# A change to a kernel

A Trainium2 kernel in Tile. Each change is traced through the code before it is run; then its result is given, and at the end why.

## The inputs

The reference program's inputs, by name, type and shape:

~~~text
x: float32 [8, 112, 512]
ctx_512: float32 [8, 375, 128]
L0_attn_Wq: float32 [512, 512]
L0_attn_bq: float32 [512]
L0_attn_Wk: float32 [512, 512]
L0_attn_bk: float32 [512]
L0_attn_Wv: float32 [512, 512]
L0_attn_bv: float32 [512]
L0_attn_Wo: float32 [512, 512]
L0_attn_bo: float32 [512]
L0_xattn_Wq: float32 [512, 512]
L0_xattn_Wkv_expand: float32 [1024, 128]
L0_xattn_Wout: float32 [512, 512]
L0_ffn_w_gating: float32 [2, 512, 2048]
L0_ffn_w_linear: float32 [2048, 512]
~~~

## The kernel

This version passes the check below.

~~~python
from contextlib import ExitStack
import concourse.bass as bass
import concourse.tile as tile
from concourse import bass_utils, mybir
from concourse.masks import make_identity
from concourse._compat import with_exitstack
F32 = mybir.dt.float32
FR = mybir.dt.float32r
BF = mybir.dt.bfloat16
F8 = mybir.dt.float8e4
I32 = mybir.dt.int32
AF = mybir.ActivationFunctionType
ALU = mybir.AluOpType
PSUM = bass.MemoryType.PSUM
B = 8
S = 112
D = 512
H = 16
DH = 32
NC_ = 4
GB = 4
NG = B // GB
GT = GB * S
HID = 2048
NH = HID // 128
SCALE = 1.0 / 32.0 ** 0.5
NEG = -1.0e30
BIG = 3.0e38
EPS = 1e-5
@with_exitstack
def kernel_body(
    ctx: ExitStack,
    tc: tile.TileContext,
    x, ctxT, Wq, bq, bqs, Wk, bk, bks, Wv, bv, Wo, bo,
    xWqT, WkvT, WoutT, wgat, wlin, cosT, sinT, cmask, out,
):
    nc = tc.nc
    const = ctx.enter_context(tc.tile_pool(name="const", bufs=1))
    wpool = ctx.enter_context(tc.tile_pool(name="w", bufs=1))
    wst = ctx.enter_context(tc.tile_pool(name="wst", bufs=2))
    act = ctx.enter_context(tc.tile_pool(name="act", bufs=1))
    sb = ctx.enter_context(tc.tile_pool(name="sb", bufs=2))
    small = ctx.enter_context(tc.tile_pool(name="small", bufs=4))
    p_s = ctx.enter_context(tc.tile_pool(name="p_s", bufs=1, space=PSUM))
    p_m = ctx.enter_context(tc.tile_pool(name="p_m", bufs=4, space=PSUM))
    ident = const.tile([128, 128], F32, name="ident")
    make_identity(nc, ident)
    x_sb = act.tile([S, B, D], F32, name="x_sb")
    for b in range(B):
        nc.sync.dma_start(out=x_sb[:, b, :], in_=x[b])
    def load_split(name, src, shape, bufs_tag, bufs):
        hi = wpool.tile(shape, FR, tag=bufs_tag + "h", name=name + "h", bufs=bufs)
        lo = wpool.tile(shape, FR, tag=bufs_tag + "l", name=name + "l", bufs=bufs)
        nc.gpsimd.dma_start(out=hi, in_=src)
        for c in range(4):
            st = wst.tile([128, 512], F32, tag="wst", name=name + f"s{c}")
            if len(shape) == 3:
                hs, ls, ss = hi[:, c, :], lo[:, c, :], src[:, c, :]
            else:
                w = shape[1] // 4
                sl = slice(c * w, (c + 1) * w)
                hs, ls, ss = hi[:, sl], lo[:, sl], src[:, sl]
                st = st[:, :w]
            nc.sync.dma_start(out=st, in_=ss)
            nc.vector.tensor_tensor(ls, st, hs.bitcast(F32), ALU.subtract)
        return hi, lo
    def wload(name, w):
        return load_split(name, w.rearrange("(c p) n -> p c n", p=128), [128, 4, 512], "w", 4)
    def col4(name, v):
        t = const.tile([128, 4], F32, name=name)
        nc.sync.dma_start(out=t, in_=v.rearrange("(c p) -> p c", p=128), allow_slow_non_contiguous=True)
        return t
    wq = wload("wq", Wq)
    wk = wload("wk", Wk)
    cos = const.tile([128, S], F32, name="cos")
    nc.sync.dma_start(out=cos, in_=cosT)
    sin = const.tile([128, S], F32, name="sin")
    nc.sync.dma_start(out=sin, in_=sinT)
    mask = const.tile([S, S], F32, name="mask")
    nc.sync.dma_start(out=mask, in_=cmask)
    bq_t = col4("bq_t", bq)
    bqs_t = col4("bqs_t", bqs)
    bk_t = col4("bk_t", bk)
    bks_t = col4("bks_t", bks)
    bv_t = const.tile([S, D], F32, name="bv_t")
    nc.sync.dma_start(out=bv_t, in_=bv.rearrange("(o n) -> o n", o=1).broadcast_to([S, D]))
    bo_t = const.tile([S, D], F32, name="bo_t")
    nc.sync.dma_start(out=bo_t, in_=bo.rearrange("(o n) -> o n", o=1).broadcast_to([S, D]))
    wv = wload("wv", Wv)
    wo = wload("wo", Wo)
    def layernorm(b, name):
        xb = x_sb[:, b, :]
        st = small.tile([S, 6], F32, tag="st", name=f"st{name}")
        nc.vector.bn_stats(st, xb)
        mv = small.tile([S, 2], F32, tag="mv", name=f"mv{name}")
        nc.vector.bn_aggr(mv, st)
        v = small.tile([S, 1], F32, tag="v", name=f"v{name}")
        nc.vector.tensor_scalar(v, mv[:, 1:2], EPS, None, ALU.add)
        sh = small.tile([S, 1], I32, tag="sh", name=f"sh{name}")
        nc.vector.tensor_scalar(sh, v.bitcast(I32), 1, None, ALU.logical_shift_right)
        yi = small.tile([S, 1], I32, tag="yi", name=f"yi{name}")
        nc.vector.tensor_scalar(yi, sh, -1.0, float(0x5F3759DF), ALU.mult, ALU.add)
        y = yi.bitcast(F32)
        for i in range(3):
            t = small.tile([S, 1], F32, tag="nt", name=f"nt{name}{i}")
            nc.vector.scalar_tensor_tensor(t, y, v, y, ALU.mult, ALU.mult)
            u = small.tile([S, 1], F32, tag="nu", name=f"nu{name}{i}")
            nc.vector.tensor_scalar(u, t, -0.5, 1.5, ALU.mult, ALU.add)
            y2 = small.tile([S, 1], F32, tag="ny", name=f"ny{name}{i}")
            nc.vector.tensor_tensor(y2, y, u, ALU.mult)
            y = y2
        xn = sb.tile([S, D], F32, tag="xn", name=f"xn{name}")
        nc.vector.tensor_scalar(xn, xb, mv[:, 0:1], y, ALU.subtract, ALU.mult)
        ps = p_m.tile([128, 4, S], F32, tag="m", name=f"lt{name}")
        for c in range(4):
            nc.tensor.transpose(ps[:, c, :], xn[:, c * 128 : (c + 1) * 128], ident[:S, :S])
        return ps
    def split_evac(hi, lo, src):
        nc.scalar.copy(hi, src)
        nc.vector.tensor_tensor(lo, src, hi.bitcast(F32), ALU.subtract)
    def mm3(ps, pairs):
        n = len(pairs) * 3
        i = 0
        for (lh, ll), (rh, rl) in pairs:
            for a, r in ((lh, rh), (lh, rl), (ll, rh)):
                nc.tensor.matmul(out=ps, lhsT=a, rhs=r, start=(i == 0), stop=(i == n - 1))
                i += 1
    def xnT_tiles(g, name):
        hi = act.tile([128, 4, GT], FR, tag="xnh", name=f"xh{name}{g}")
        lo = act.tile([128, 4, GT], FR, tag="xnl", name=f"xl{name}{g}")
        return hi, lo
    def proj_fm(w, xn, m, name):
        ps = p_m.tile([128, GT], F32, tag="m", name=name)
        mm3(ps, [((w[0][:, c, m * 128 : (m + 1) * 128], w[1][:, c, m * 128 : (m + 1) * 128]),
                  (xn[0][:, c, :], xn[1][:, c, :])) for c in range(4)])
        return ps
    cosb = cos.unsqueeze(1).broadcast_to([128, GB, S])
    sinb = sin.unsqueeze(1).broadcast_to([128, GB, S])
    swap = [i ^ 1 for i in range(32)]
    def rope_evac(dst, ps, b1, b2, name):
        psv = ps.rearrange("p (b s) -> p b s", b=GB)
        dv = dst.rearrange("p (b s) -> p b s", b=GB)
        sh = sb.tile([128, GB, S], F32, tag="rsh", name=f"rsh{name}")
        nc.vector.stream_shuffle(sh.rearrange("p b s -> p (b s)"), ps, swap)
        nc.vector.scalar_tensor_tensor(dv, psv, b1, cosb, ALU.add, ALU.mult)
        t2 = sb.tile([128, GB, S], F32, tag="rt2", name=f"rt2{name}")
        nc.vector.scalar_tensor_tensor(t2, sh, b2, sinb, ALU.add, ALU.mult)
        nc.vector.tensor_tensor(dv, dv, t2, ALU.add)
    s_ps = p_s.tile([S, 4, 512], F32, name="s_ps")
    def attention(q, k, v, boff, bi, name):
        ts = slice(boff * S, (boff + 1) * S)
        nm = small.tile([S, H], F32, tag="nm", name=f"nm{name}")
        l = small.tile([S, H], F32, tag="l", name=f"l{name}")
        av = p_m.tile([128, 4, S], F32, tag="m", name=f"av{name}")
        for c in range(4):
            sm = sb.tile([S, 4, S], F32, tag="sm", name=f"sm{name}{c}", bufs=2)
            for r in range(4):
                rs = slice(r * 32, (r + 1) * 32)
                nc.tensor.matmul(out=s_ps[:, r, c * S : (c + 1) * S], lhsT=q[rs, c, ts], rhs=k[rs, c, ts],
                                 start=True, stop=True)
            for r in range(4):
                h = c * 4 + r
                nc.vector.tensor_tensor_reduce(
                    sm[:, r, :], s_ps[:, r, c * S : (c + 1) * S], mask, -SCALE, BIG,
                    ALU.add, ALU.min, nm[:, h : h + 1])
                nc.scalar.activation(sm[:, r, :], sm[:, r, :], AF.Exp, bias=nm[:, h : h + 1],
                                     scale=-1.0, accum_out=l[:, h : h + 1])
            pt = p_m.tile([S, 4, S], F32, tag="m", name=f"pt{name}{c}")
            for r in range(4):
                nc.tensor.transpose(pt[:, r, :], sm[:, r, :], ident[:S, :S])
            pts = sb.tile([S, 4, S], F32, tag="pts", name=f"pts{name}{c}", bufs=2)
            if c % 2 == 0:
                nc.scalar.copy(pts, pt)
            else:
                nc.vector.tensor_copy(pts, pt)
            for r in range(4):
                h = c * 4 + r
                nc.tensor.matmul(out=av[r * 32 : (r + 1) * 32, c, :], lhsT=v[:, h * 32 : (h + 1) * 32],
                                 rhs=pts[:, r, :], start=True, stop=True)
        rl = small.tile([S, H], F32, tag="rl", name=f"rl{name}")
        nc.vector.reciprocal(rl, l)
        rb = p_m.tile([128, 4, S], F32, tag="m", name=f"rb{name}")
        rlx = sb.tile([S, H, DH], F32, tag="rlx", name=f"rlx{name}", bufs=1)
        nc.gpsimd.tensor_copy(rlx, rl.unsqueeze(2).broadcast_to([S, H, DH]))
        for c in range(4):
            nc.tensor.transpose(rb[:, c, :], rlx[:, c * 4 : c * 4 + 4, :].rearrange("p h d -> p (h d)"), ident[:S, :S])
        rbs = sb.tile([128, 4, S], F32, tag="rbs", name=f"rbs{name}")
        nc.scalar.copy(rbs, rb)
        ot = rbs
        nc.vector.tensor_tensor(ot, av, rbs, ALU.mult)
        oh = sb.tile([128, 4, S], FR, tag="oh", name=f"oh{name}")
        ol = sb.tile([128, 4, S], FR, tag="ol", name=f"ol{name}")
        split_evac(oh, ol, ot)
        return oh, ol
    def out_proj(w, o, b, name):
        ps = p_m.tile([S, D], F32, tag="m", name=name)
        mm3(ps, [((o[0][:, c, :], o[1][:, c, :]), (w[0][:, c, :], w[1][:, c, :])) for c in range(4)])
        nc.vector.tensor_tensor(x_sb[:, b, :], ps, x_sb[:, b, :], ALU.add)
    def ln_group(g, name):
        xn = xnT_tiles(g, name)
        for j in range(GB):
            ps = layernorm(g * GB + j, f"{name}{g}_{j}")
            sl = slice(j * S, (j + 1) * S)
            split_evac(xn[0][:, :, sl], xn[1][:, :, sl], ps)
        return xn
    def qk_tiles(g, name):
        q = act.tile([128, 4, GT], F32, tag="q", name=f"q{name}{g}", bufs=1)
        k = act.tile([128, 4, GT], F32, tag="k", name=f"k{name}{g}", bufs=1)
        return q, k
    qkv = []
    for g in range(NG):
        xn = ln_group(g, "a")
        q, k = qk_tiles(g, "a")
        for m in range(4):
            rope_evac(q[:, m, :], proj_fm(wq, xn, m, f"pq{g}{m}"), bq_t[:, m : m + 1], bqs_t[:, m : m + 1], f"q{g}{m}")
            rope_evac(k[:, m, :], proj_fm(wk, xn, m, f"pk{g}{m}"), bk_t[:, m : m + 1], bks_t[:, m : m + 1], f"k{g}{m}")
        vs = []
        for j in range(GB):
            ps = p_m.tile([S, D], F32, tag="m", name=f"pv{g}{j}")
            sl = slice(j * S, (j + 1) * S)
            mm3(ps, [((xn[0][:, c, sl], xn[1][:, c, sl]), (wv[0][:, c, :], wv[1][:, c, :])) for c in range(4)])
            v = act.tile([S, D], F32, tag="v", name=f"v{g}{j}", bufs=4)
            nc.vector.tensor_tensor(v, ps, bv_t, ALU.add)
            vs.append(v)
            b = g * GB + j
            nc.gpsimd.tensor_tensor(x_sb[:, b, :], x_sb[:, b, :], bo_t, ALU.add)
        for j in range(GB):
            b = g * GB + j
            o = attention(q, k, vs[j], j, b, f"a{b}")
            out_proj(wo, o, b, f"po{b}")
    wxq = wload("wxq", xWqT)
    wkv = load_split("wkv", WkvT, [128, 1024], "wkv", 1)
    wxo = wload("wxo", WoutT)
    ch = act.tile([128, GT], FR, tag="ch", name="ch", bufs=1)
    cl = act.tile([128, GT], FR, tag="cl", name="cl", bufs=1)
    for g in range(NG):
        cf = sb.tile([128, GT], F32, tag="cf", name=f"cf{g}", bufs=1)
        for t, eng in ((ch, nc.gpsimd), (cf, nc.sync)):
            eng.dma_start(out=t.rearrange("p (b s) -> p b s", b=GB),
                          in_=ctxT[:, g * GB : (g + 1) * GB, 0:S])
        nc.vector.tensor_tensor(cl, cf, ch.bitcast(F32), ALU.subtract)
        q, k = qk_tiles(g, "x")
        for m in range(4):
            ps = p_m.tile([128, GT], F32, tag="m", name=f"xk{g}{m}")
            sl = slice(m * 128, (m + 1) * 128)
            mm3(ps, [((wkv[0][:, sl], wkv[1][:, sl]), (ch, cl))])
            nc.scalar.copy(k[:, m, :], ps)
        vs = []
        for j in range(GB):
            ps = p_m.tile([S, D], F32, tag="m", name=f"xv{g}{j}")
            sl = slice(j * S, (j + 1) * S)
            mm3(ps, [((ch[:, sl], cl[:, sl]), (wkv[0][:, 512:], wkv[1][:, 512:]))])
            v = act.tile([S, D], F32, tag="v", name=f"xvs{g}{j}", bufs=4)
            nc.scalar.copy(v, ps)
            vs.append(v)
        xn = ln_group(g, "x")
        for m in range(4):
            nc.scalar.copy(q[:, m, :], proj_fm(wxq, xn, m, f"xq{g}{m}"))
        for j in range(GB):
            b = g * GB + j
            o = attention(q, k, vs[j], j, b, f"x{b}")
            out_proj(wxo, o, b, f"xo{b}")
    wg = wpool.tile([128, 2, 4, HID], F8, tag="fwg", name="wg")
    for i in range(2):
        nc.gpsimd.dma_start(out=wg[:, i, :, :], in_=wgat[i].rearrange("(c p) n -> p c n", p=128))
    wl = wpool.tile([128, NH, D], F8, tag="fwl", name="wl")
    nc.gpsimd.dma_start(out=wl, in_=wlin.rearrange("(c p) n -> p c n", p=128))
    for g in range(NG):
        x8 = act.tile([128, 4, GT], F8, tag="x8", name=f"x8{g}")
        for j in range(GB):
            ps = layernorm(g * GB + j, f"f{g}_{j}")
            nc.vector.tensor_copy(x8[:, :, j * S : (j + 1) * S], ps, saturate=True)
        a8 = act.tile([128, NH, GT], F8, tag="q", name=f"a8{g}", bufs=1)
        for m in range(NH):
            ms = slice(m * 128, (m + 1) * 128)
            pss = []
            for i in range(2):
                ps = p_m.tile([128, GT], F32, tag="m", name=f"ff{g}{m}{i}")
                for c in range(4):
                    nc.tensor.matmul(out=ps, lhsT=wg[:, i, c, ms], rhs=x8[:, c, :], start=(c == 0), stop=(c == 3))
                pss.append(ps)
            gb = sb.tile([128, GT], BF, tag="gb", name=f"gb{g}{m}")
            nc.scalar.copy(gb, pss[0])
            gl = sb.tile([128, GT], BF, tag="gl", name=f"gl{g}{m}")
            nc.scalar.activation(gl, gb, AF.Gelu_apprx_tanh)
            fb = sb.tile([128, GT], BF, tag="fb", name=f"fb{g}{m}")
            nc.vector.tensor_copy(fb, pss[1])
            ab = sb.tile([128, GT], BF, tag="ab", name=f"ab{g}{m}")
            nc.vector.tensor_tensor(ab, gl, fb, ALU.mult)
            nc.vector.tensor_copy(a8[:, m, :], ab, saturate=True)
        for j in range(GB):
            b = g * GB + j
            ps = p_m.tile([S, D], F32, tag="m", name=f"fo{b}")
            for m in range(NH):
                nc.tensor.matmul(out=ps, lhsT=a8[:, m, j * S : (j + 1) * S], rhs=wl[:, m, :],
                                 start=(m == 0), stop=(m == NH - 1))
            ob = sb.tile([S, D], BF, tag="ob", name=f"ob{b}")
            nc.scalar.copy(ob, ps)
            nc.vector.tensor_tensor(x_sb[:, b, :], x_sb[:, b, :], ob, ALU.add)
            nc.sync.dma_start(out=out[b], in_=x_sb[:, b, :])
_NAMES = ["x", "ctxT", "Wq", "bq", "bqs", "Wk", "bk", "bks", "Wv", "bv", "Wo", "bo",
          "xWqT", "WkvT", "WoutT", "wgat", "wlin", "cosT", "sinT", "cmask"]
def kernel(**inputs):
    import numpy as np
    import concourse.bacc as _bacc
    import concourse.tile as _tile
    from concourse.bass_utils import run_bass_kernel_spmd as _run
    pos = np.arange(S, dtype=np.float32)[None, :]
    exps = -np.arange(0, DH, 2, dtype=np.float32) / np.float32(DH)
    thetas = np.repeat(np.power(np.float32(10000.0), exps).astype(np.float32), 2)
    ang = (thetas[:, None] * pos).astype(np.float32)
    cosT = np.tile(np.cos(ang), (4, 1)).astype(np.float32)
    sgn = np.where(np.arange(DH) % 2 == 0, -1.0, 1.0).astype(np.float32)[:, None]
    sinT = np.tile(np.sin(ang) * sgn, (4, 1)).astype(np.float32)
    cmask = np.where(np.arange(S)[None, :] > np.arange(S)[:, None], NEG, 0.0).astype(np.float32)
    pair = np.arange(D) ^ 1
    i = {k: np.asarray(v) for k, v in inputs.items()}
    vals = {
        "x": i["x"],
        "ctxT": i["ctx_512"].transpose(2, 0, 1),
        "Wq": i["L0_attn_Wq"], "bq": i["L0_attn_bq"], "bqs": i["L0_attn_bq"][pair],
        "Wk": i["L0_attn_Wk"], "bk": i["L0_attn_bk"], "bks": i["L0_attn_bk"][pair],
        "Wv": i["L0_attn_Wv"], "bv": i["L0_attn_bv"], "Wo": i["L0_attn_Wo"], "bo": i["L0_attn_bo"],
        "xWqT": i["L0_xattn_Wq"].T, "WkvT": i["L0_xattn_Wkv_expand"].T, "WoutT": i["L0_xattn_Wout"].T,
        "wgat": i["L0_ffn_w_gating"], "wlin": i["L0_ffn_w_linear"],
        "cosT": cosT, "sinT": sinT, "cmask": cmask,
    }
    nc = _bacc.Bacc("TRN2", target_bir_lowering=False, num_devices=1)
    arrays, args = {}, []
    for n in _NAMES:
        a = np.ascontiguousarray(vals[n])
        arrays[f"in_{n}_dram"] = a
        args.append(nc.dram_tensor(f"in_{n}_dram", a.shape, mybir.dt.from_np(a.dtype), kind="ExternalInput").ap())
    args.append(nc.dram_tensor("out_0_dram", (B, S, D), F32, kind="ExternalOutput").ap())
    with _tile.TileContext(nc) as tc:
        kernel_body(tc, *args)
    r = _run(nc, [arrays], core_ids=[0])
    return r.results[0]["out_0_dram"]
~~~

## The check

Each version is built for the chip and then run in the instruction-level simulator with its race detector on. The run must end, and the outputs must be finite and agree with the reference within bounds. A version can fail by a data race, a semaphore race, a deadlock, NaN or inf, wrong values, a read of memory that it has not written, or a refusal by the build. The simulator fills memory that was never written with NaN and refuses most reads of bytes that still belong to an earlier tile. Tile gives a tile its slot at its first write; tiles of one tag take their slots in the order in which the code first writes them, while other ready work may be reordered; a deadlock over slots is found when the kernel is built.

## Change 1, to the kernel above

~~~diff
--- before.py
+++ after.py
@@ -17,7 +17,6 @@
 D = 512
 H = 16
 DH = 32
-NC_ = 4
 GB = 4
 NG = B // GB
 GT = GB * S
@@ -27,75 +26,74 @@
 NEG = -1.0e30
 BIG = 3.0e38
 EPS = 1e-5
+LT = 2
+LA = 3
 @with_exitstack
 def kernel_body(
     ctx: ExitStack,
     tc: tile.TileContext,
-    x, ctxT, Wq, bq, bqs, Wk, bk, bks, Wv, bv, Wo, bo,
+    x, ctxT, Wq, bq, Wk, bk, Wv, bv, Wo, bo,
     xWqT, WkvT, WoutT, wgat, wlin, cosT, sinT, cmask, out,
 ):
     nc = tc.nc
     const = ctx.enter_context(tc.tile_pool(name="const", bufs=1))
     wpool = ctx.enter_context(tc.tile_pool(name="w", bufs=1))
-    wst = ctx.enter_context(tc.tile_pool(name="wst", bufs=2))
     act = ctx.enter_context(tc.tile_pool(name="act", bufs=1))
     sb = ctx.enter_context(tc.tile_pool(name="sb", bufs=2))
     small = ctx.enter_context(tc.tile_pool(name="small", bufs=4))
-    p_s = ctx.enter_context(tc.tile_pool(name="p_s", bufs=1, space=PSUM))
-    p_m = ctx.enter_context(tc.tile_pool(name="p_m", bufs=4, space=PSUM))
+    p_s = ctx.enter_context(tc.tile_pool(name="p_s", bufs=3, space=PSUM))
+    p_t = ctx.enter_context(tc.tile_pool(name="p_t", bufs=2, space=PSUM))
+    p_av = ctx.enter_context(tc.tile_pool(name="p_av", bufs=1, space=PSUM))
+    p_m = ctx.enter_context(tc.tile_pool(name="p_m", bufs=2, space=PSUM))
     ident = const.tile([128, 128], F32, name="ident")
     make_identity(nc, ident)
     x_sb = act.tile([S, B, D], F32, name="x_sb")
-    for b in range(B):
+    def load_x(b):
         nc.sync.dma_start(out=x_sb[:, b, :], in_=x[b])
-    def load_split(name, src, shape, bufs_tag, bufs):
-        hi = wpool.tile(shape, FR, tag=bufs_tag + "h", name=name + "h", bufs=bufs)
-        lo = wpool.tile(shape, FR, tag=bufs_tag + "l", name=name + "l", bufs=bufs)
-        nc.gpsimd.dma_start(out=hi, in_=src)
+    def split_w(hi, lo, src, name, eng, n):
+        st = sb.tile([128, 512], F32, tag="wst", name=name, bufs=3)
+        st = st[:, :n]
+        nc.sync.dma_start(out=st, in_=src)
+        nc.scalar.copy(hi, st)
+        eng.tensor_tensor(lo, st, hi.bitcast(F32), ALU.subtract)
+    def wload(name, w, engs):
+        hi = wpool.tile([128, 4, 512], FR, tag="wh", name=name + "h", bufs=4)
+        lo = wpool.tile([128, 4, 512], FR, tag="wl", name=name + "l", bufs=4)
         for c in range(4):
-            st = wst.tile([128, 512], F32, tag="wst", name=name + f"s{c}")
-            if len(shape) == 3:
-                hs, ls, ss = hi[:, c, :], lo[:, c, :], src[:, c, :]
-            else:
-                w = shape[1] // 4
-                sl = slice(c * w, (c + 1) * w)
-                hs, ls, ss = hi[:, sl], lo[:, sl], src[:, sl]
-                st = st[:, :w]
-            nc.sync.dma_start(out=st, in_=ss)
-            nc.vector.tensor_tensor(ls, st, hs.bitcast(F32), ALU.subtract)
+            split_w(hi[:, c, :], lo[:, c, :], w[c * 128 : (c + 1) * 128, :], f"{name}s{c}", engs[c % len(engs)], 512)
         return hi, lo
-    def wload(name, w):
-        return load_split(name, w.rearrange("(c p) n -> p c n", p=128), [128, 4, 512], "w", 4)
-    def col4(name, v):
-        t = const.tile([128, 4], F32, name=name)
-        nc.sync.dma_start(out=t, in_=v.rearrange("(c p) -> p c", p=128), allow_slow_non_contiguous=True)
+    V, G = nc.vector, nc.gpsimd
+    for b in range(GB):
+        load_x(b)
+    def constload(name, src, shape):
+        t = const.tile(shape, F32, name=name)
+        nc.scalar.dma_start(out=t, in_=src)
         return t
-    wq = wload("wq", Wq)
-    wk = wload("wk", Wk)
-    cos = const.tile([128, S], F32, name="cos")
-    nc.sync.dma_start(out=cos, in_=cosT)
-    sin = const.tile([128, S], F32, name="sin")
-    nc.sync.dma_start(out=sin, in_=sinT)
-    mask = const.tile([S, S], F32, name="mask")
-    nc.sync.dma_start(out=mask, in_=cmask)
-    bq_t = col4("bq_t", bq)
-    bqs_t = col4("bqs_t", bqs)
-    bk_t = col4("bk_t", bk)
-    bks_t = col4("bks_t", bks)
+    cos = constload("cos", cosT, [128, S])
+    sin = constload("sin", sinT, [128, S])
+    mask = constload("mask", cmask, [S, S])
+    bq_t = constload("bq_t", bq, [128, 4])
+    bk_t = constload("bk_t", bk, [128, 4])
+    wq = wload("wq", Wq, [V, G])
+    wk = wload("wk", Wk, [V, G])
     bv_t = const.tile([S, D], F32, name="bv_t")
-    nc.sync.dma_start(out=bv_t, in_=bv.rearrange("(o n) -> o n", o=1).broadcast_to([S, D]))
+    nc.scalar.dma_start(out=bv_t, in_=bv.rearrange("(o n) -> o n", o=1).broadcast_to([S, D]))
     bo_t = const.tile([S, D], F32, name="bo_t")
-    nc.sync.dma_start(out=bo_t, in_=bo.rearrange("(o n) -> o n", o=1).broadcast_to([S, D]))
-    wv = wload("wv", Wv)
-    wo = wload("wo", Wo)
-    def layernorm(b, name):
+    nc.scalar.dma_start(out=bo_t, in_=bo.rearrange("(o n) -> o n", o=1).broadcast_to([S, D]))
+    wv = wload("wv", Wv, [V, G])
+    for b in range(GB, B):
+        load_x(b)
+    W = {}
+    flags = set()
+    def ln_stats(b, name):
         xb = x_sb[:, b, :]
         st = small.tile([S, 6], F32, tag="st", name=f"st{name}")
         nc.vector.bn_stats(st, xb)
         mv = small.tile([S, 2], F32, tag="mv", name=f"mv{name}")
         nc.vector.bn_aggr(mv, st)
+        g = nc.gpsimd
         v = small.tile([S, 1], F32, tag="v", name=f"v{name}")
-        nc.vector.tensor_scalar(v, mv[:, 1:2], EPS, None, ALU.add)
+        g.tensor_scalar(v, mv[:, 1:2], EPS, None, ALU.add)
         sh = small.tile([S, 1], I32, tag="sh", name=f"sh{name}")
         nc.vector.tensor_scalar(sh, v.bitcast(I32), 1, None, ALU.logical_shift_right)
         yi = small.tile([S, 1], I32, tag="yi", name=f"yi{name}")
@@ -103,182 +101,167 @@
         y = yi.bitcast(F32)
         for i in range(3):
             t = small.tile([S, 1], F32, tag="nt", name=f"nt{name}{i}")
-            nc.vector.scalar_tensor_tensor(t, y, v, y, ALU.mult, ALU.mult)
+            g.tensor_tensor(t, y, y, ALU.mult)
+            t2 = small.tile([S, 1], F32, tag="nt2", name=f"nq{name}{i}")
+            g.tensor_tensor(t2, t, v, ALU.mult)
             u = small.tile([S, 1], F32, tag="nu", name=f"nu{name}{i}")
-            nc.vector.tensor_scalar(u, t, -0.5, 1.5, ALU.mult, ALU.add)
+            g.tensor_scalar(u, t2, -0.5, 1.5, ALU.mult, ALU.add)
             y2 = small.tile([S, 1], F32, tag="ny", name=f"ny{name}{i}")
-            nc.vector.tensor_tensor(y2, y, u, ALU.mult)
+            g.tensor_tensor(y2, y, u, ALU.mult)
             y = y2
-        xn = sb.tile([S, D], F32, tag="xn", name=f"xn{name}")
+        xn = sb.tile([S, D], F32, tag="xn", name=f"xn{name}", bufs=3)
         nc.vector.tensor_scalar(xn, xb, mv[:, 0:1], y, ALU.subtract, ALU.mult)
-        ps = p_m.tile([128, 4, S], F32, tag="m", name=f"lt{name}")
+        return xn
+    def ln_transpose(xn, name):
+        ps = p_m.tile([128, 512], F32, tag="m", name=f"lt{name}")
+        psv = ps[:, : 4 * S].rearrange("p (c s) -> p c s", c=4)
         for c in range(4):
-            nc.tensor.transpose(ps[:, c, :], xn[:, c * 128 : (c + 1) * 128], ident[:S, :S])
-        return ps
+            nc.tensor.transpose(psv[:, c, :], xn[:, c * 128 : (c + 1) * 128], ident[:S, :S])
+        return psv
     def split_evac(hi, lo, src):
         nc.scalar.copy(hi, src)
         nc.vector.tensor_tensor(lo, src, hi.bitcast(F32), ALU.subtract)
-    def mm3(ps, pairs):
+    def mm3(ps, pairs, cost):
         n = len(pairs) * 3
         i = 0
         for (lh, ll), (rh, rl) in pairs:
             for a, r in ((lh, rh), (lh, rl), (ll, rh)):
                 nc.tensor.matmul(out=ps, lhsT=a, rhs=r, start=(i == 0), stop=(i == n - 1))
                 i += 1
-    def xnT_tiles(g, name):
-        hi = act.tile([128, 4, GT], FR, tag="xnh", name=f"xh{name}{g}")
-        lo = act.tile([128, 4, GT], FR, tag="xnl", name=f"xl{name}{g}")
-        return hi, lo
+            yield 3 * cost
+    xn_t = {}
+    def xn_tiles(key):
+        if key not in xn_t:
+            hi = act.tile([128, 4, GT], FR, tag="xnh", name=f"xh{key[0]}{key[1]}", bufs=1)
+            lo = act.tile([128, 4, GT], FR, tag="xnl", name=f"xl{key[0]}{key[1]}", bufs=1)
+            xn_t[key] = (hi, lo)
+        return xn_t[key]
+    def ln_finish(kind, b, xn):
+        g, j = divmod(b, GB)
+        sl = slice(j * S, (j + 1) * S)
+        psv = ln_transpose(xn, f"{kind}{b}")
+        if kind == "f":
+            if ("f", g) not in xn_t:
+                xn_t["f", g] = act.tile([128, 4, GT], F8, tag="x8", name=f"x8{g}", bufs=2)
+            nc.vector.tensor_copy(xn_t["f", g][:, :, sl], psv, saturate=True)
+        else:
+            t = xn_tiles((kind, g))
+            split_evac(t[0][:, :, sl], t[1][:, :, sl], psv)
+        if j == GB - 1:
+            flags.add(("ln", kind, g))
     def proj_fm(w, xn, m, name):
-        ps = p_m.tile([128, GT], F32, tag="m", name=name)
-        mm3(ps, [((w[0][:, c, m * 128 : (m + 1) * 128], w[1][:, c, m * 128 : (m + 1) * 128]),
-                  (xn[0][:, c, :], xn[1][:, c, :])) for c in range(4)])
+        ps = p_m.tile([128, 512], F32, tag="m", name=name)[:, :GT]
+        ms = slice(m * 128, (m + 1) * 128)
+        yield from mm3(ps, [((w[0][:, c, ms], w[1][:, c, ms]), (xn[0][:, c, :], xn[1][:, c, :])) for c in range(4)], 187)
         return ps
     cosb = cos.unsqueeze(1).broadcast_to([128, GB, S])
     sinb = sin.unsqueeze(1).broadcast_to([128, GB, S])
-    swap = [i ^ 1 for i in range(32)]
-    def rope_evac(dst, ps, b1, b2, name):
-        psv = ps.rearrange("p (b s) -> p b s", b=GB)
-        dv = dst.rearrange("p (b s) -> p b s", b=GB)
-        sh = sb.tile([128, GB, S], F32, tag="rsh", name=f"rsh{name}")
-        nc.vector.stream_shuffle(sh.rearrange("p b s -> p (b s)"), ps, swap)
-        nc.vector.scalar_tensor_tensor(dv, psv, b1, cosb, ALU.add, ALU.mult)
-        t2 = sb.tile([128, GB, S], F32, tag="rt2", name=f"rt2{name}")
-        nc.vector.scalar_tensor_tensor(t2, sh, b2, sinb, ALU.add, ALU.mult)
-        nc.vector.tensor_tensor(dv, dv, t2, ALU.add)
-    s_ps = p_s.tile([S, 4, 512], F32, name="s_ps")
-    def attention(q, k, v, boff, bi, name):
-        ts = slice(boff * S, (boff + 1) * S)
-        nm = small.tile([S, H], F32, tag="nm", name=f"nm{name}")
-        l = small.tile([S, H], F32, tag="l", name=f"l{name}")
-        av = p_m.tile([128, 4, S], F32, tag="m", name=f"av{name}")
-        for c in range(4):
-            sm = sb.tile([S, 4, S], F32, tag="sm", name=f"sm{name}{c}", bufs=2)
-            for r in range(4):
-                rs = slice(r * 32, (r + 1) * 32)
-                nc.tensor.matmul(out=s_ps[:, r, c * S : (c + 1) * S], lhsT=q[rs, c, ts], rhs=k[rs, c, ts],
-                                 start=True, stop=True)
-            for r in range(4):
-                h = c * 4 + r
-                nc.vector.tensor_tensor_reduce(
-                    sm[:, r, :], s_ps[:, r, c * S : (c + 1) * S], mask, -SCALE, BIG,
-                    ALU.add, ALU.min, nm[:, h : h + 1])
-                nc.scalar.activation(sm[:, r, :], sm[:, r, :], AF.Exp, bias=nm[:, h : h + 1],
-                                     scale=-1.0, accum_out=l[:, h : h + 1])
-            pt = p_m.tile([S, 4, S], F32, tag="m", name=f"pt{name}{c}")
-            for r in range(4):
-                nc.tensor.transpose(pt[:, r, :], sm[:, r, :], ident[:S, :S])
-            pts = sb.tile([S, 4, S], F32, tag="pts", name=f"pts{name}{c}", bufs=2)
-            if c % 2 == 0:
-                nc.scalar.copy(pts, pt)
-            else:
-                nc.vector.tensor_copy(pts, pt)
-            for r in range(4):
-                h = c * 4 + r
-                nc.tensor.matmul(out=av[r * 32 : (r + 1) * 32, c, :], lhsT=v[:, h * 32 : (h + 1) * 32],
-                                 rhs=pts[:, r, :], start=True, stop=True)
-        rl = small.tile([S, H], F32, tag="rl", name=f"rl{name}")
-        nc.vector.reciprocal(rl, l)
-        rb = p_m.tile([128, 4, S], F32, tag="m", name=f"rb{name}")
-        rlx = sb.tile([S, H, DH], F32, tag="rlx", name=f"rlx{name}", bufs=1)
-        nc.gpsimd.tensor_copy(rlx, rl.unsqueeze(2).broadcast_to([S, H, DH]))
-        for c in range(4):
-            nc.tensor.transpose(rb[:, c, :], rlx[:, c * 4 : c * 4 + 4, :].rearrange("p h d -> p (h d)"), ident[:S, :S])
-        rbs = sb.tile([128, 4, S], F32, tag="rbs", name=f"rbs{name}")
-        nc.scalar.copy(rbs, rb)
-        ot = rbs
-        nc.vector.tensor_tensor(ot, av, rbs, ALU.mult)
-        oh = sb.tile([128, 4, S], FR, tag="oh", name=f"oh{name}")
-        ol = sb.tile([128, 4, S], FR, tag="ol", name=f"ol{name}")
-        split_evac(oh, ol, ot)
-        return oh, ol
-    def out_proj(w, o, b, name):
-        ps = p_m.tile([S, D], F32, tag="m", name=name)
-        mm3(ps, [((o[0][:, c, :], o[1][:, c, :]), (w[0][:, c, :], w[1][:, c, :])) for c in range(4)])
-        nc.vector.tensor_tensor(x_sb[:, b, :], ps, x_sb[:, b, :], ALU.add)
-    def ln_group(g, name):
-        xn = xnT_tiles(g, name)
-        for j in range(GB):
-            ps = layernorm(g * GB + j, f"{name}{g}_{j}")
-            sl = slice(j * S, (j + 1) * S)
-            split_evac(xn[0][:, :, sl], xn[1][:, :, sl], ps)
-        return xn
-    def qk_tiles(g, name):
-        q = act.tile([128, 4, GT], F32, tag="q", name=f"q{name}{g}", bufs=1)
-        k = act.tile([128, 4, GT], F32, tag="k", name=f"k{name}{g}", bufs=1)
-        return q, k
-    qkv = []
-    for g in range(NG):
-        xn = ln_group(g, "a")
-        q, k = qk_tiles(g, "a")
-        for m in range(4):
-            rope_evac(q[:, m, :], proj_fm(wq, xn, m, f"pq{g}{m}"), bq_t[:, m : m + 1], bqs_t[:, m : m + 1], f"q{g}{m}")
-            rope_evac(k[:, m, :], proj_fm(wk, xn, m, f"pk{g}{m}"), bk_t[:, m : m + 1], bks_t[:, m : m + 1], f"k{g}{m}")
-        vs = []
-        for j in range(GB):
-            ps = p_m.tile([S, D], F32, tag="m", name=f"pv{g}{j}")
-            sl = slice(j * S, (j + 1) * S)
-            mm3(ps, [((xn[0][:, c, sl], xn[1][:, c, sl]), (wv[0][:, c, :], wv[1][:, c, :])) for c in range(4)])
-            v = act.tile([S, D], F32, tag="v", name=f"v{g}{j}", bufs=4)
-            nc.vector.tensor_tensor(v, ps, bv_t, ALU.add)
-            vs.append(v)
-            b = g * GB + j
-            nc.gpsimd.tensor_tensor(x_sb[:, b, :], x_sb[:, b, :], bo_t, ALU.add)
+    def rope_evac(dst, ps, bias, name):
+        qr = sb.tile([128, GB, S], F32, tag="qr", name=f"qr{name}")
+        nc.scalar.activation(qr.rearrange("p b s -> p (b s)"), ps, AF.Identity, bias=bias)
+        qs = sb.tile([128, GB, S], F32, tag="qs", name=f"qs{name}")
+        qp = qr.rearrange("(h two) b s -> h two (b s)", two=2)
+        sp = qs.rearrange("(h two) b s -> h two (b s)", two=2)
+        nc.sync.dma_start(out=sp[:, 0, :], in_=qp[:, 1, :])
+        nc.sync.dma_start(out=sp[:, 1, :], in_=qp[:, 0, :])
+        nc.vector.tensor_tensor(qr, qr, cosb, ALU.mult)
+        nc.gpsimd.tensor_tensor(qs, qs, sinb, ALU.mult)
+        nc.vector.tensor_tensor(dst.rearrange("p (b s) -> p b s", b=GB), qr, qs, ALU.add)
+    QK = {}
+    VT = {}
+    def qk_tiles(kind, g):
+        QK[kind, g] = tuple(
+            act.tile([128, 4, GT], F32, tag=t, name=f"{t}{kind}{g}", bufs=2) for t in ("q", "k"))
+        return QK[kind, g]
+    def v_tile(kind, b):
+        VT[kind, b] = act.tile([S, D], F32, tag="v", name=f"v{kind}{b}", bufs=8)
+        return VT[kind, b]
+    def self_qkv(g):
         for j in range(GB):
             b = g * GB + j
-            o = attention(q, k, vs[j], j, b, f"a{b}")
-            out_proj(wo, o, b, f"po{b}")
-    wxq = wload("wxq", xWqT)
-    wkv = load_split("wkv", WkvT, [128, 1024], "wkv", 1)
-    wxo = wload("wxo", WoutT)
-    ch = act.tile([128, GT], FR, tag="ch", name="ch", bufs=1)
-    cl = act.tile([128, GT], FR, tag="cl", name="cl", bufs=1)
-    for g in range(NG):
-        cf = sb.tile([128, GT], F32, tag="cf", name=f"cf{g}", bufs=1)
-        for t, eng in ((ch, nc.gpsimd), (cf, nc.sync)):
-            eng.dma_start(out=t.rearrange("p (b s) -> p b s", b=GB),
-                          in_=ctxT[:, g * GB : (g + 1) * GB, 0:S])
-        nc.vector.tensor_tensor(cl, cf, ch.bitcast(F32), ALU.subtract)
-        q, k = qk_tiles(g, "x")
+            ln_finish("a", b, ln_stats(b, f"a{b}"))
+            nc.gpsimd.tensor_tensor(x_sb[:, b, :], x_sb[:, b, :], bo_t, ALU.add)
+            yield 400
+        xn = xn_tiles(("a", g))
+        q, k = qk_tiles("a", g)
         for m in range(4):
-            ps = p_m.tile([128, GT], F32, tag="m", name=f"xk{g}{m}")
+            for w, bias, dst, n in ((wq, bq_t, q, "q"), (wk, bk_t, k, "k")):
+                ps = yield from proj_fm(w, xn, m, f"p{n}{g}{m}")
+                rope_evac(dst[:, m, :], ps, bias[:, m : m + 1], f"{n}{g}{m}")
+        for j in range(GB):
+            ps = p_m.tile([128, 512], F32, tag="m", name=f"pv{g}{j}")[:S, :]
+            sl = slice(j * S, (j + 1) * S)
+            yield from mm3(ps, [((xn[0][:, c, sl], xn[1][:, c, sl]), (wv[0][:, c, :], wv[1][:, c, :])) for c in range(4)], 213)
+            nc.vector.tensor_tensor(v_tile("a", g * GB + j), ps, bv_t, ALU.add)
+        flags.add(("qkv", "a", g))
+    def cross_kv(g):
+        wkv = W["kv"]
+        ch = act.tile([128, GT], FR, tag="ch", name=f"ch{g}", bufs=1)
+        cl = act.tile([128, GT], FR, tag="cl", name=f"cl{g}", bufs=1)
+        st = sb.tile([128, 512], F32, tag="wst", name=f"cs{g}", bufs=3)[:, :GT]
+        nc.sync.dma_start(out=st.rearrange("p (b s) -> p b s", b=GB), in_=ctxT[:, g * GB : (g + 1) * GB, 0:S])
+        nc.scalar.copy(ch, st)
+        nc.gpsimd.tensor_tensor(cl, st, ch.bitcast(F32), ALU.subtract)
+        q, k = qk_tiles("x", g)
+        for m in range(4):
+            ps = p_m.tile([128, 512], F32, tag="m", name=f"xk{g}{m}")[:, :GT]
             sl = slice(m * 128, (m + 1) * 128)
-            mm3(ps, [((wkv[0][:, sl], wkv[1][:, sl]), (ch, cl))])
+            yield from mm3(ps, [((wkv[0][:, sl], wkv[1][:, sl]), (ch, cl))], 187)
             nc.scalar.copy(k[:, m, :], ps)
-        vs = []
         for j in range(GB):
-            ps = p_m.tile([S, D], F32, tag="m", name=f"xv{g}{j}")
+            ps = p_m.tile([128, 512], F32, tag="m", name=f"xv{g}{j}")[:S, :]
             sl = slice(j * S, (j + 1) * S)
-            mm3(ps, [((ch[:, sl], cl[:, sl]), (wkv[0][:, 512:], wkv[1][:, 512:]))])
-            v = act.tile([S, D], F32, tag="v", name=f"xvs{g}{j}", bufs=4)
-            nc.scalar.copy(v, ps)
-            vs.append(v)
-        xn = ln_group(g, "x")
+            yield from mm3(ps, [((ch[:, sl], cl[:, sl]), (wkv[0][:, 512:], wkv[1][:, 512:]))], 213)
+            nc.scalar.copy(v_tile("x", g * GB + j), ps)
+    def cross_q(g):
+        xn = xn_tiles(("x", g))
+        q, _ = QK["x", g]
         for m in range(4):
-            nc.scalar.copy(q[:, m, :], proj_fm(wxq, xn, m, f"xq{g}{m}"))
-        for j in range(GB):
-            b = g * GB + j
-            o = attention(q, k, vs[j], j, b, f"x{b}")
-            out_proj(wxo, o, b, f"xo{b}")
-    wg = wpool.tile([128, 2, 4, HID], F8, tag="fwg", name="wg")
-    for i in range(2):
-        nc.gpsimd.dma_start(out=wg[:, i, :, :], in_=wgat[i].rearrange("(c p) n -> p c n", p=128))
-    wl = wpool.tile([128, NH, D], F8, tag="fwl", name="wl")
-    nc.gpsimd.dma_start(out=wl, in_=wlin.rearrange("(c p) n -> p c n", p=128))
-    for g in range(NG):
-        x8 = act.tile([128, 4, GT], F8, tag="x8", name=f"x8{g}")
-        for j in range(GB):
-            ps = layernorm(g * GB + j, f"f{g}_{j}")
-            nc.vector.tensor_copy(x8[:, :, j * S : (j + 1) * S], ps, saturate=True)
-        a8 = act.tile([128, NH, GT], F8, tag="q", name=f"a8{g}", bufs=1)
+            ps = yield from proj_fm(W["xq"], xn, m, f"xq{g}{m}")
+            nc.scalar.copy(q[:, m, :], ps)
+        flags.add(("qkv", "x", g))
+    def load_kv():
+        hi = wpool.tile([128, 1024], FR, name="wkvh")
+        lo = wpool.tile([128, 1024], FR, name="wkvl")
+        for c in range(2):
+            sl = slice(c * 512, (c + 1) * 512)
+            split_w(hi[:, sl], lo[:, sl], WkvT[:, sl], f"wkvs{c}", G, 512)
+        W["kv"] = hi, lo
+        return
+        yield
+    def load_w(key, w):
+        W[key] = wload("w" + key, w, [G])
+        return
+        yield
+    def load_ffn_gate():
+        t = []
+        for i, tag in enumerate(("wh", "wl")):
+            wg = wpool.tile([128, 4, HID], F8, tag=tag, name=f"wg{i}", bufs=4)
+            nc.gpsimd.dma_start(out=wg, in_=wgat[i].rearrange("(c p) n -> p c n", p=128))
+            t.append(wg)
+        W["g"] = t
+        return
+        yield
+    def load_ffn_lin():
+        wl = wpool.tile([128, NH, D], F8, tag="wh", name="wlin", bufs=4)
+        nc.gpsimd.dma_start(out=wl, in_=wlin.rearrange("(c p) n -> p c n", p=128))
+        W["l"] = wl
+        return
+        yield
+    A8 = {}
+    def ffn1(g):
+        x8 = xn_t["f", g]
+        a8 = act.tile([128, NH, GT], F8, tag="q", name=f"a8{g}", bufs=2)
+        A8[g] = a8
         for m in range(NH):
             ms = slice(m * 128, (m + 1) * 128)
             pss = []
             for i in range(2):
-                ps = p_m.tile([128, GT], F32, tag="m", name=f"ff{g}{m}{i}")
+                ps = p_m.tile([128, 512], F32, tag="m", name=f"ff{g}{m}{i}")[:, :GT]
                 for c in range(4):
-                    nc.tensor.matmul(out=ps, lhsT=wg[:, i, c, ms], rhs=x8[:, c, :], start=(c == 0), stop=(c == 3))
+                    nc.tensor.matmul(out=ps, lhsT=W["g"][i][:, c, ms], rhs=x8[:, c, :], start=(c == 0), stop=(c == 3))
                 pss.append(ps)
+                yield 4 * 187
             gb = sb.tile([128, GT], BF, tag="gb", name=f"gb{g}{m}")
             nc.scalar.copy(gb, pss[0])
             gl = sb.tile([128, GT], BF, tag="gl", name=f"gl{g}{m}")
@@ -288,17 +271,154 @@
             ab = sb.tile([128, GT], BF, tag="ab", name=f"ab{g}{m}")
             nc.vector.tensor_tensor(ab, gl, fb, ALU.mult)
             nc.vector.tensor_copy(a8[:, m, :], ab, saturate=True)
+    def ffn2(g):
         for j in range(GB):
             b = g * GB + j
-            ps = p_m.tile([S, D], F32, tag="m", name=f"fo{b}")
+            ps = p_m.tile([128, 512], F32, tag="m", name=f"fo{b}")[:S, :]
             for m in range(NH):
-                nc.tensor.matmul(out=ps, lhsT=a8[:, m, j * S : (j + 1) * S], rhs=wl[:, m, :],
+                nc.tensor.matmul(out=ps, lhsT=A8[g][:, m, j * S : (j + 1) * S], rhs=W["l"][:, m, :],
                                  start=(m == 0), stop=(m == NH - 1))
+                if m % 4 == 3:
+                    yield 4 * 213
             ob = sb.tile([S, D], BF, tag="ob", name=f"ob{b}")
             nc.scalar.copy(ob, ps)
             nc.vector.tensor_tensor(x_sb[:, b, :], x_sb[:, b, :], ob, ALU.add)
             nc.sync.dma_start(out=out[b], in_=x_sb[:, b, :])
-_NAMES = ["x", "ctxT", "Wq", "bq", "bqs", "Wk", "bk", "bks", "Wv", "bv", "Wo", "bo",
+    def attention_lane():
+        chunks = [(kd, b, c) for kd, g in (("a", 0), ("a", 1), ("x", 0), ("x", 1))
+                  for b in range(g * GB, (g + 1) * GB) for c in range(4)]
+        n = len(chunks)
+        P, NM, L, AV, PT = {}, {}, {}, {}, {}
+        later = []
+        def at(i, f):
+            later.append((i, f))
+        def scores(i, half):
+            kd, b, c = chunks[i]
+            g, j = divmod(b, GB)
+            q, k = QK[kd, g]
+            ts = slice(j * S, (j + 1) * S)
+            if half == 0:
+                P[i] = sb.tile([S, 4, S], F32, tag="sm", name=f"sm{i}", bufs=LT + 2)
+                NM[i] = small.tile([S, 4], F32, tag="nm", name=f"nm{i}")
+                L[i] = small.tile([S, 4], F32, tag="l", name=f"l{i}")
+            for r in (0, 1) if half == 0 else (2, 3):
+                rs = slice(r * 32, (r + 1) * 32)
+                ps = p_s.tile([S, 512], F32, tag="s", name=f"s{i}_{r}")[:, :S]
+                nc.tensor.matmul(out=ps, lhsT=q[rs, c, ts], rhs=k[rs, c, ts], start=True, stop=True)
+                p = P[i][:, r, :]
+                nc.vector.tensor_tensor_reduce(p, ps, mask, -SCALE, BIG, ALU.add, ALU.min, NM[i][:, r : r + 1])
+                nc.scalar.activation(p, p, AF.Exp, bias=NM[i][:, r : r + 1], scale=-1.0, accum_out=L[i][:, r : r + 1])
+            if half == 1:
+                rl = small.tile([S, 4], F32, tag="rl", name=f"rl{i}")
+                nc.vector.reciprocal(rl, L[i])
+                nc.gpsimd.tensor_tensor(P[i], P[i], rl.unsqueeze(2).broadcast_to([S, 4, S]), ALU.mult)
+        def transposes(i):
+            ps = p_t.tile([S, 512], F32, tag="t", name=f"pt{i}")[:, : 4 * S].rearrange("p (r s) -> p r s", r=4)
+            for r in range(4):
+                nc.tensor.transpose(ps[:, r, :], P[i][:, r, :], ident[:S, :S])
+            PT[i] = sb.tile([S, 4, S], F32, tag="pts", name=f"pts{i}", bufs=2)
+            if i % 2 == 0:
+                nc.scalar.copy(PT[i], ps)
+            else:
+                nc.vector.tensor_copy(PT[i], ps)
+        def attn_v(i):
+            kd, b, c = chunks[i]
+            v = VT[kd, b]
+            if c == 0:
+                AV[b] = p_av.tile([128, 512], F32, tag="av", name=f"av{kd}{b}")[:, : 4 * S].rearrange("p (c s) -> p c s", c=4)
+            for r in range(4):
+                h = c * 4 + r
+                nc.tensor.matmul(out=AV[b][r * 32 : (r + 1) * 32, c, :], lhsT=v[:, h * 32 : (h + 1) * 32],
+                                 rhs=PT[i][:, r, :], start=True, stop=True)
+            if c == 3:
+                oh = sb.tile([128, 4, S], FR, tag="oh", name=f"oh{kd}{b}")
+                ol = sb.tile([128, 4, S], FR, tag="ol", name=f"ol{kd}{b}")
+                split_evac(oh, ol, AV[b])
+                at(i + LA + 1, lambda: out_proj(kd, b, oh, ol))
+        def out_proj(kd, b, oh, ol):
+            w = wo if kd == "a" else W["xo"]
+            ps = p_m.tile([128, 512], F32, tag="m", name=f"o{kd}{b}")[:S, :]
+            yield from mm3(ps, [((oh[:, c, :], ol[:, c, :]), (w[0][:, c, :], w[1][:, c, :])) for c in range(4)], 213)
+            nc.vector.tensor_tensor(x_sb[:, b, :], ps, x_sb[:, b, :], ALU.add)
+            nk = "x" if kd == "a" else "f"
+            xn = ln_stats(b, f"{nk}{b}")
+            at(b and cur[0] + 2 or cur[0] + 2, lambda: lnf(nk, b, xn))
+        def lnf(nk, b, xn):
+            ln_finish(nk, b, xn)
+            yield 400
+        cur = [0]
+        i = 0
+        while i < n + LA or later:
+            cur[0] = i
+            if i < n:
+                kd, b, _ = chunks[i]
+                while ("qkv", kd, b // GB) not in flags:
+                    yield None
+                scores(i, 0)
+                yield 374
+                scores(i, 1)
+                yield 374
+            if 0 <= i - LT < n:
+                transposes(i - LT)
+                yield 373
+            if 0 <= i - LA < n:
+                attn_v(i - LA)
+                yield 280
+            due = [t for t in later if t[0] <= i]
+            for t in due:
+                later.remove(t)
+                yield from t[1]()
+            flags.add(("step", i))
+            i += 1
+    def wait(flag):
+        while flag not in flags:
+            yield None
+    def fill_lane():
+        yield from self_qkv(1)
+        yield from load_w("xq", xWqT)
+        yield from load_kv()
+        yield from cross_kv(0)
+        yield from wait(("ln", "x", 0))
+        yield from cross_q(0)
+        yield from load_w("xo", WoutT)
+        yield from load_ffn_gate()
+        yield from wait(("step", 34))
+        yield from cross_kv(1)
+        yield from wait(("ln", "x", 1))
+        yield from cross_q(1)
+        yield from load_ffn_lin()
+        yield from wait(("ln", "f", 0))
+        yield from ffn1(0)
+        yield from ffn2(0)
+        yield from wait(("ln", "f", 1))
+        yield from ffn1(1)
+        yield from ffn2(1)
+    for _ in self_qkv(0):
+        pass
+    wo = wload("wo", Wo, [G])
+    lanes = [attention_lane(), fill_lane()]
+    done = [0.0, 0.0]
+    alive = [True, True]
+    RATIO = 0.9
+    while any(alive):
+        first = 0 if (alive[0] and (not alive[1] or done[0] * RATIO <= done[1])) else 1
+        moved = False
+        for k in (first, 1 - first):
+            if not alive[k]:
+                continue
+            try:
+                c = next(lanes[k])
+            except StopIteration:
+                alive[k] = False
+                moved = True
+                break
+            if c is not None:
+                done[k] += c
+                moved = True
+                break
+            done[k] = max(done[k], done[1 - k] * (RATIO if k == 1 else 1 / RATIO))
+        assert moved or not any(alive), "lanes wait for each other"
+_NAMES = ["x", "ctxT", "Wq", "bq", "Wk", "bk", "Wv", "bv", "Wo", "bo",
           "xWqT", "WkvT", "WoutT", "wgat", "wlin", "cosT", "sinT", "cmask"]
 def kernel(**inputs):
     import numpy as np
@@ -313,13 +433,12 @@
     sgn = np.where(np.arange(DH) % 2 == 0, -1.0, 1.0).astype(np.float32)[:, None]
     sinT = np.tile(np.sin(ang) * sgn, (4, 1)).astype(np.float32)
     cmask = np.where(np.arange(S)[None, :] > np.arange(S)[:, None], NEG, 0.0).astype(np.float32)
-    pair = np.arange(D) ^ 1
     i = {k: np.asarray(v) for k, v in inputs.items()}
     vals = {
         "x": i["x"],
         "ctxT": i["ctx_512"].transpose(2, 0, 1),
-        "Wq": i["L0_attn_Wq"], "bq": i["L0_attn_bq"], "bqs": i["L0_attn_bq"][pair],
-        "Wk": i["L0_attn_Wk"], "bk": i["L0_attn_bk"], "bks": i["L0_attn_bk"][pair],
+        "Wq": i["L0_attn_Wq"], "bq": i["L0_attn_bq"].reshape(4, 128).T,
+        "Wk": i["L0_attn_Wk"], "bk": i["L0_attn_bk"].reshape(4, 128).T,
         "Wv": i["L0_attn_Wv"], "bv": i["L0_attn_bv"], "Wo": i["L0_attn_Wo"], "bo": i["L0_attn_bo"],
         "xWqT": i["L0_xattn_Wq"].T, "WkvT": i["L0_xattn_Wkv_expand"].T, "WoutT": i["L0_xattn_Wout"].T,
         "wgat": i["L0_ffn_w_gating"], "wlin": i["L0_ffn_w_linear"],
~~~

### Trace

1. Hunks in order.
- `NC_` goes; `LT = 2` and `LA = 3` come; `bqs` and `bks` go.
- PSUM pools become `p_s` 3, `p_t` 2, `p_av` 1, `p_m` 2. Pool `wst` becomes tag "wst" in `sb`, bufs=3.
- `split_w` makes `hi` by a ScalarE copy and `lo` on VectorE or GpSimd. Constants load on the ACT queue.
- The Newton steps move to GpSimd; "xn" gets bufs=3; `mm3` becomes a generator.
- `rope_evac` swaps partition pairs by two SBUF-to-SBUF DMAs, with tags "qr" and "qs".
- "q" and "k" get bufs=2, "v" 8, "x8" 2. The fp8 weights share "wh" and "wl".
- Attention and fill become two lanes, interleaved while the program is traced.
- The host passes `bq` and `bk` as [128, 4].

2. PSUM space. Every tile is 512 fp32 wide, one bank each: 3 + 2 + 1 + 2 = 8 banks of 8. It fits. Each score row tile has its own tile `s{i}_{r}`, so row tiles live together do not share a bank.

3. SBUF space, bytes per partition, each tile padded to 32.
- `const`: 512 + 3×448 + 2×32 + 2×2048 = 6016.
- `wpool`: "wh" and "wl" 2×4×8192 = 65536. `wg` is 4×2048 = 8192 and `wlin` 16×512 = 8192, so the slots do not grow. `wkvh` and `wkvl` add 8192. Sum 73728.
- `act`: `x_sb` 16384, "xnh" and "xnl" 14336, "x8" 3584, "q" and "k" 4×7168 = 28672, "v" 16384, "ch" and "cl" 3584. Sum 82944.
- `sb`: "wst" 6144, "xn" 6144, "qr" and "qs" 7168, four bf16 tags 8×896 = 7168, "ob" 2048, "sm" 7168, "pts" 3584, "oh" and "ol" 7168. Sum 46592.
- `small`: 12 tags × 4 × 32 = 1536.
- Total 210816. The Trainium skill, "SBUF — State Buffer", gives about 208 KiB usable, 212992 bytes. That leaves about 2000 bytes, less anything `make_identity` allocates. It fits narrowly.

4. First use of `rope_evac`. `for _ in self_qkv(0): pass` runs before the lanes exist, so the call for `q00` is the first new mechanism after the layer norms. `nc.scalar.activation(qr..., ps, AF.Identity, bias=bias)` writes all of `qr`, 128 × 448, with the bias added before the swap. `bq.reshape(4, 128).T` puts element c×128+p at [p, c], as `col4` did, so dropping `bqs` is sound arithmetic.

5. The views. `qp = qr.rearrange("(h two) b s -> h two (b s)", two=2)` has shape [64, 2, 448]. A row is 448 elements. `qp[:, 1, :]` has offset 448 and pattern [[896, 64], [1, 448]]; `sp[:, 0, :]` has offset 0 and the same pattern. Indexing removes the middle dim, so no later dim steps partitions. Dim 0 steps two rows, and the start partition is 1 for one side of each DMA.

6. Is such a pattern legal on the SBUF side of a DMA? The Trainium skill, "DMA: Bandwidth & Descriptors", says the partition comes from dim 0 only and warns about later dims, which step 5 clears. The one-row rule for dim 0 is stated for compute engines, and no compute instruction uses `qp` or `sp`. On a two-row step in dim 0 of a DMA the Trainium skill does not say. Read flat, the first DMA writes partitions 0, 2, ..., 126 of `qs` from 1, 3, ..., 127, and the second writes the odd ones. Together they cover `qs`, matching `swap = [i ^ 1 ...]`.

7. Order around these DMAs. `nc.vector.tensor_tensor(qr, qr, cosb, ALU.mult)` overwrites what both DMAs read, and `nc.gpsimd.tensor_tensor(qs, qs, sinb, ALU.mult)` reads what they write. All four accesses go through the tiles `qr` and `qs`, so Tile draws the waits. The two DMAs write interleaved, disjoint partitions. Whether the build, the overlap tracking and the race detector follow a strided partition pattern is not in the printed lines; this stays an open risk.

8. Slots of "m", bufs=2, shared by both lanes. Can a lane hold a slot across a `yield` while the other takes two? In `self_qkv(1)`, `ps` is open over four yields. Meanwhile the attention lane runs `out_proj` (one "m" tile, open over its own yields) or `lnf`. Each lane holds one tile, and each reads it out before asking for another, so two slots do. `ffn1` differs: `pss[0]` is unread until after the second group, with `yield 4 * 187` after each.

9. `ffn1(0)` by hand. It starts after ("ln", "f", 0). Batch 3 of "x" ends at chunk 47; `attn_v(47)` runs at step 50, `out_proj` is due at 47 + 3 + 1 = 51, `lnf` at 53. The attention lane still has `out_proj` for batches 4 to 7, at steps 55, 59, 63 and 67, so the lanes overlap here. Take trace order ff0 (slot A), `o` first matmuls (slot B), ff1, then the rest of `o`. ff1 needs a slot. ff0 is released by `nc.scalar.copy(gb, pss[0])`, which needs only ff0's matmuls and a "gb" slot. Tile may reorder ready work, so that copy runs and ff1 takes slot A. The order ff0, ff1, `o` resolves the same way. No cycle forms.

10. Weight slots, bufs=4. First-write order on "wh": wq, wk, wv, wo, wxq, wxo, wg0, wlin. wxq waits on wq, and wxo on wk or wv; all are released after `self_qkv(1)`. wg0 takes the third of those. wlin waits for wo (last read at step 35) or wxq (after `cross_q(1)`), both traced earlier. On "wl" wg1 is seventh and fits likewise.

11. "q" and "k", bufs=2. `cross_kv(0)` is traced after `self_qkv(1)`, and kx0 needs the slot of ka0, last read by `scores(15)`. `self_qkv(1)` sets its flag, which the attention lane needs only at i = 16, so `scores(15)` depends on nothing later. vx0 needs va0, freed by `attn_v(3)`. `wait(("step", 34))` places kx1 after `scores(31)` and `attn_v(31)`. a80 takes the slot of qx0, last read at `scores(47)`; a81 that of qx1.

12. "xnh" and "xnl", bufs=1. Order: a0, a1, x0, x1. `lnf("x", 0)` comes at step 9, possibly before `self_qkv(1)` ends. The a1 tile is written first, at the fill lane's first `next`. The x0 write waits for a1's release while its `lt` tile holds one "m" slot. The fill lane needs further "m" tiles to finish with a1, first written later in tag order. At step 9 attention has spent about 9×1400 + 2556 ≈ 14000, so fill has spent about 12700 of 1600 + 8×2244 + 4×2556 = 29776, and a1 is still being read.

13. Follow it. `lt` for x0 pins slot A; fill can cycle through slot B. At step 11 `out_proj` b=1 uses B and frees it. At step 13 `lnf("x", 1)` writes `ltx1`. Attention has then spent about 14400 + 4×1400 + 2556 ≈ 22500, fill about 20300, which is in the first V projection (these start at 19552). `ltx1` takes the second slot once it frees, and its evacuation also needs the x0 tile. `pv11` to `pv13` come later in tag order, need an "m" slot, and read `xn` a1. So a1 is never released, x0 never gets its slot, and both "m" slots stay pinned. Step 8's assumption that each tile drains at once fails here.

14. Weighing. The slot cycle of step 13 follows from fixed trace costs and is found at build. A refusal of the strided DMA in step 6, or of space in step 3, is only possible. The forecast is a deadlock over "m" and "xnh"/"xnl".

Verdict before the run: it deadlocks (chance of passing: 5 in 100).

### Result

The version deadlocked.

~~~text
DeadlockException: Deadlock detected!
Tile xhx0_1247 (needed by I-1249, InstTensorCopy from kernel.py::122) is waiting for a slot of tag 'xnh' of pool 'act' (bufs=1); all of that tag's slots are held by xha1_642.
Tile wg0_2328 (needed by I-2329, InstDMACopy from kernel.py::240) is waiting for a slot of tag 'wh' of pool 'w' (bufs=4); all of that tag's slots are held by woh_572, wvh_142, wxoh_2310, wxqh_1682.
Tile wg1_2330 (needed by I-2331, InstDMACopy from kernel.py::240) is waiting for a slot of tag 'wl' of pool 'w' (bufs=4); all of that tag's slots are held by wol_573, wvl_143, wxol_2311, wxql_1683.
Tile pv11_1538 (needed by I-1539, InstMatmult from kernel.py::129) is waiting for a slot of tag 'm' of pool 'p_m' (bufs=2); all of that tag's slots are held by ltx0_1242, ltx1_1504.
Tile oha4_2072 (needed by I-2074, InstTensorCopy from kernel.py::122) is waiting for a slot of tag 'oh' of pool 'sb' (bufs=2); all of that tag's slots are held by oha2_1553, oha3_1860.
Tile pts22_2215 (needed by I-2216, InstTensorCopy from kernel.py::321) is waiting for a slot of tag 'pts' of pool 'sb' (bufs=2); all of that tag's slots are held by pts20_2063, pts21_2111.
Tile pt24_2302 (needed by I-2303, InstMatmult from kernel.py::318) is waiting for a slot of tag 't' of pool 'p_t' (bufs=2); all of that tag's slots are held by pt22_2210, pt23_2251.
Tile sm28_2424 (needed by I-2429, InstCustomDveAnt from kernel.py::309) is waiting for a slot of tag 'sm' of pool 'sb' (bufs=4); all of that tag's slots are held by sm24_2185, sm25_2224, sm26_2277, sm27_2340.
Tile s28_3_2439 (needed by I-2440, InstMatmult from kernel.py::307) is waiting for a slot of tag 's' of pool 'p_s' (bufs=3); all of that tag's slots are held by s28_0_2427, s28_1_2431, s28_2_2435.
Tile ch1_2739 (needed by I-2743, InstTensorCopy from kernel.py::203) is waiting for a slot of tag 'ch' of pool 'act' (bufs=1); all of that tag's slots are held by ch0_1710.
[cut]
~~~

## Trying a fix

Step 13 found it: `xhx0_1247` waits on `xha1_642` ('xnh', bufs=1), and `pv11_1538` on `ltx0_1242` and `ltx1_1504` ('m', bufs=2). `lnf` must wait until the previous group's readers are traced; group 1 against `cross_q(0)` needs the same. A second buffer overruns step 3's margin of about 2000 bytes.

~~~diff
--- before.py
+++ after.py
@@ -345,4 +345,6 @@
             at(b and cur[0] + 2 or cur[0] + 2, lambda: lnf(nk, b, xn))
         def lnf(nk, b, xn):
+            if nk == "x":
+                yield from wait(("qkv", "a", 1) if b < GB else ("qkv", "x", 0))
             ln_finish(nk, b, xn)
             yield 400
~~~

Each x group's first transposes now follow every reader of the previous xn tile in trace order. The fill lane reaches both flags without the stalled step, so the lanes cannot wait on each other. `cross_kv(0)` may be traced before `scores(15)` and `attn_v(15)`, but those need no later "m" tile. Slot totals stay unchanged. The strided partition DMAs, the narrow SBUF space and races remain unproved; they are the main risk. Chance of passing: 77 in 100.

The patched version was refused by the build.

~~~text
AssertionError: lanes wait for each other
  line 457, in kernel: kernel_body(tc, *args)
  line 422, in kernel_body: assert moved or not any(alive), "lanes wait for each other"
~~~

### A second try, on top of the first

The first try closed the cycle over trace order but fell short: its new wait meets the lane driver, and the build stops at the assertion before any slot check. `lnf` for batch 4 is due at step 25. By the fixed costs `cross_q(0)`, 8976 long, is then likely unfinished, so attention yields `None`. In the same pass the fill lane resumes, traces the last projection's end, adds ("qkv", "x", 0), passes `load_w` and `load_ffn_gate`, which yield nothing, and yields `None` at `wait(("step", 34))`. Both answers are `None` though the flag is now set, so `moved` stays false. `lnf` yields a count after its flag; `cross_q` must too. That also mends group 1's flag before `wait(("ln", "f", 0))`, and leaves the assertion alone.

~~~diff
--- before.py
+++ after.py
@@ -221,4 +221,5 @@
             nc.scalar.copy(q[:, m, :], ps)
         flags.add(("qkv", "x", g))
+        yield 0
     def load_kv():
         hi = wpool.tile([128, 1024], FR, name="wkvh")
~~~

The pass that sets the flag now counts as a move, and the next pass lets attention resume with 400 or 374. Every other flag is already followed by a count before its lane can wait. `yield 0` adds no instruction and no cost, so trace order still puts all readers before the next xn tile. The slot check has not yet run on this order; space, the strided DMAs and races are still open. Chance of passing: 77 in 100.

The patched version passed the check.

The run confirms the two patches together: the patch cures the fault for the check, though the patched version was not run on a chip. The group 1 halves of the wait and of `yield 0` were not tested alone. The first try's "needs the same" is too strong: by the fixed costs, when `lnf` for batch 4 comes due at step 25, `cross_q(0)` has already opened its last "m" tile, so its remaining reads need no further slot. Given up: attention waits at step 9, so chunks 10 to 15 no longer interleave with `self_qkv(1)`. "Every other flag" is too wide: no count stands between `flags.add(("step", i))` and the possible `yield None` at `i` 48. By the fixed costs ("qkv", "x", 1) is set before then, and no lane waits for that step flag.

## Why change 1 failed

The rule is the check's slot rule: a tile gets its slot at its first write, and tiles of one tag are first written in code order. The original kernel also had one "xnh" slot, but there each `ln_group` was traced after every reader of the previous `xn`.

On a chip. The build stops while the instructions are being ordered, so no program exists and nothing reaches a chip.

The trace in hindsight. The forecast of the trace was right, and step 13 decided it.

False steps:
- Step 8, "so two slots do": an `lt` tile can stay held, as step 13 corrected.
- Step 12, "9×1400 + 2556 ≈ 14000" and fill "about 12700": that sum is 15156, and the true counts are 14980 and 13942.
- Step 13, "≈ 22500, fill about 20300": the counts are 23540 and 21469, still inside the first V projection.

Steps 6 and 7 rested on unprinted builder behaviour. The patched version keeps the strided DMAs and the 210816 bytes of step 3, so the build and simulator accept both.

To carry over. When generators interleave lanes at trace time, take each tile of a tag whose slots are all taken and check that all uses of at least one tile holding a slot are traced before its first write. If they are not, count the slots of other tags held by work that waits for it against the slots those uses still need. A wait added between the lanes must also be checked against the driver's test for progress.
